# A change to a kernel

A Trainium2 kernel in raw Bass. Each change is traced through the code before it is run; then its result is given, and at the end why.

## The inputs

From the reference program:

~~~python
kernel_name = 'mk_sandwich_d1_jaxref_r4_36eee2'
~~~

The reference program's inputs, by name, type and shape:

~~~text
L0_attn_x: float32 [4, 1024, 512]
L0_attn_w_qkv: float32 [1536, 512]
L0_attn_b_qkv: float32 [1536]
L0_attn_w_out: float32 [512, 512]
L0_attn_b_out: float32 [512]
L0_ffn_gate_w: float32 [512, 1536]
L0_ffn_up_w: float32 [512, 1536]
L0_ffn_down_w: float32 [1536, 512]
L0_ffn_gate_scale: float32 [1536]
L0_ffn_up_scale: float32 [1536]
L0_ffn_down_scale: float32 [512]
~~~

## The kernel

This version passes the check below. Parts that the changes do not touch are left out, as marked.

~~~python
from contextlib import ExitStack
import numpy as np
import concourse.bass as bass
from concourse import mybir
F32 = mybir.dt.float32
F16 = mybir.dt.float16
U32 = mybir.dt.uint32
ALU = mybir.AluOpType
ACT = mybir.ActivationFunctionType
AX = mybir.AxisListType
RMAX = bass.bass_isa.ReduceOp.max
P = 128
D = 512
KT = D // P
I = 1536
IT = I // P
H = 16
DH = D // H
HG = P // DH
TOK = 256
T = TOK // P
# ... lines 22 to 27 left out
SQUARE_FLOOR = 3 * D * 2.0 ** -14
def sandwich(nc, x, w_qkv_t, b_qk, b_v, w_out_t, b_out, gate_w, up_w, down_w, gate_s, up_s, down_s,
             mask_c, decay_q_c, decay_k_c, lam_c, eye_c, out):
    units = x.shape[0] // TOK
    per_seq = 1024 // TOK
    x_u = x.rearrange("(n t p) d -> n p t d", t=T, p=P)
    out_u = out.rearrange("(n t p) d -> n t p d", t=T, p=P)
    with ExitStack() as ctx:
        def sb(name, shape, dt=F32):
            return ctx.enter_context(nc.sbuf_tensor(name, shape, dt))
        def sem(name):
            return ctx.enter_context(nc.semaphore(name))
        wqkv_hi = sb("wqkv_hi", [P, KT, 3 * D], F16)
        wqkv_lo = sb("wqkv_lo", [P, KT, 3 * D], F16)
        wout_hl = sb("wout_hl", [P, 2, KT, D], F16)
        gate_q = sb("gate_q", [P, KT, I], F16)
        up_q = sb("up_q", [P, KT, I], F16)
        down_q = sb("down_q", [P, IT, D], F16)
        mask = sb("mask", [P, H, P])
        decay_q = sb("decay_q", [P, D])
        decay_k = sb("decay_k", [P, D])
        lam = sb("lam", [P, KT, P])
        eye = sb("eye", [P, P])
        bqk = sb("bqk", [P, 2 * KT])
        bv = sb("bv", [P, D])
        bo = sb("bo", [P, D])
        ds_t = sb("ds_t", [P, D])
        gs_t = sb("gs_t", [P, IT])
        us_t = sb("us_t", [P, IT])
        small = sb("small", [P, 64])
        eps_t = sb("eps_t", [P, 2, T])
# ... lines 59 to 64 stand in the diff
        v_hl = sb("v_hl", [P, T, H, 2, DH], F16)
        kd = sb("kd", [P, T, D])
        p32 = sb("p32", [P, 2, D])
        o32 = sb("o32", [P, T, D])
        o_t = sb("o_t", [P, T, 2, KT, P], F16)
        o_scale = sb("o_scale", [P, 5, T])
        y32 = sb("y32", [P, T, D])
        state = sb("state", [P, KT, P])
        state_d = sb("state_d", [P, KT, P])
        x1 = sb("x1", [P, 2, T, D])
        stats = sb("stats", [P, 4, T, 6])
        mv = sb("mv", [P, 4, T, 2])
        rstd = sb("rstd", [P, 4, 2, T])
        att_pool = sb("att_pool", [P, KT * 3 * D])
        stacks = att_pool[:, 0:2 * H * TOK // 2].bitcast(F16).rearrange(
            "p (s h t) -> p s h t", s=2, h=H)
        split = att_pool[:, 2 * H * TOK // 2:KT * 3 * D].bitcast(F16)
# ... lines 82 to 85 left out
        h_hl = ffn_pool[:, 0:3072].bitcast(F16).rearrange("p (s k t) -> p s k t", s=2, k=IT)
# ... lines 87 to 89 left out
        x1_hl = ffn_pool[:, 5632:6656].bitcast(F16).rearrange("p (s k t) -> p s k t", s=2, k=KT)
        f_stage = [ffn_pool[:, n * I:(n + 1) * I] for n in range(3)]
        f_magic = [ffn_pool[:, n * I:(n + 1) * I] for n in (3, 4)]
        wout_stage = x1[:, :].rearrange("p u t d -> p (u t) d")
        bank = [ctx.enter_context(nc.psum_tensor(f"bank{n}", [P, D], F32)) for n in range(8)]
        b_gate, b_up, b_y, b_att = bank[0], bank[1], bank[2], bank[7]
        b_t = [bank[3], bank[4]]
        b_s = [bank[5], bank[6]]
        w_in = [sem(f"w_in{k}") for k in range(KT)]
        bias_in, tab_in, scl_in, wout_in = sem("bias_in"), sem("tab_in"), sem("scl_in"), sem("wout_in")
        f_in = [sem(f"f_in{n}") for n in range(3)]
        chain = sem("chain")
        w_max, w_max_all = sem("w_max"), sem("w_max_all")
        w_hi_d, w_lo_d = sem("w_hi_d"), sem("w_lo_d")
        square_d, square_mm, root_d = sem("square_d"), sem("square_mm"), sem("root_d")
        f_magic_d, f_sum_d, f_q_d = sem("f_magic_d"), sem("f_sum_d"), sem("f_q_d")
        eye_in, w_scale_d = sem("eye_in"), sem("w_scale_d")
# ... lines 107 to 118 stand in the diff
        p_hi_d, o_t_d, silu_d, h_hi_d = sem("p_hi_d"), sem("o_t_d"), sem("silu_d"), sem("h_hi_d")
        x_lo_d, v_d, kd_d, x1_lo_d = sem("x_lo_d"), sem("v_d"), sem("kd_d"), sem("x1_lo_d")
        p_d, carry_d, state_u, o_d, h_d, y_d, y2_d = (sem("p_d"), sem("carry_d"), sem("state_u"), sem("o_d"),
                                                      sem("h_d"), sem("y_d"), sem("y2_d"))
        o_half_d = sem("o_half_d")
        o_max_d, o_exp_d, o_div_d, o_mul_d, o_scaled_d, o_lo_d = (
            sem("o_max_d"), sem("o_exp_d"), sem("o_div_d"), sem("o_mul_d"), sem("o_scaled_d"), sem("o_lo_d"))
        bn_d = [sem(f"bn_d{n}") for n in range(4)]
        mv_d = [sem(f"mv_d{n}") for n in range(4)]
        nrm_d = [sem(f"nrm_d{n}") for n in range(4)]
        qk_lo_d, v_lo_d, p_lo_d, h_lo_d = sem("qk_lo_d"), sem("v_lo_d"), sem("p_lo_d"), sem("h_lo_d")
        state_dec, x1_d, fin_d = sem("state_dec"), sem("x1_d"), sem("fin_d")
        ve_d = [sem(f"ve_d{n}") for n in range(4)]
        rs_d = [sem(f"rs_d{n}") for n in range(4)]
        N_BIAS, N_TAB, N_SCL = 2, 4, 3
        LN_X, LN_Y, LN_X1, LN_Y2 = range(4)
        last = units - 1
# ... lines 136 to 140 left out
        def stage_for(n):
            return f_stage[n % 3] if n < 8 else f_stage[n % 3].rearrange("p (c n) -> p c n", n=D)
# ... lines 143 to 146 left out
        def slots(fori, slot, start, end):
            start()
            slot(1, 1, att=True, nxt=True)
            with fori(0, (units - per_seq) // per_seq) as seq:
                for j in range(2, per_seq + 2):
                    slot(seq * per_seq + j, j % per_seq, att=True, nxt=True)
            for s in range(units - per_seq + 2, units + 1):
                slot(s, s % per_seq, att=s < units, nxt=s < last)
            end()
        def early(s):
            return type(s) is int and s == 1
        def squares(n):
            buf = f_stage[n % 3] if n >= 9 else y32[:, :].rearrange("p t d -> p (t d)")
            return buf.bitcast(F16)[:, 0:I]
        def att_out(half):
            return (b_att, b_y)[half][:, :].rearrange("p (h s d) -> p h s d", s=2, d=DH)
        def heads(s, g):
            return slice(g, H, HG) if type(s) is int and s == 0 else slice(HG * g, HG * (g + 1))
        def by_head(half):
            return half.rearrange("p (h c) -> p h c", h=HG)
        block = ctx.enter_context(nc.Block())
        @block.sync
        def _(sp):
            def start():
                sp.sem_inc(y2_free, 1)
# ... lines 172 to 177 stand in the diff
                                 (decay_k[:, :], decay_k_c), (lam[:, :, :], lam_c)):
                    sp.dma_start(dst, src).then_inc(tab_in, 16)
                sp.dma_start(wout_stage, w_out_t.rearrange("(k p) n -> p k n", p=P)).then_inc(wout_in, 16)
                sp.dma_start(bo[:, :], b_out).then_inc(wout_in, 16)
                sp.dma_start(x_t[:, 1], x_u[1]).then_inc(x_in[1], 16)
# ... lines 183 to 189 stand in the diff
                    sp.wait_ge(qk_lo_d, 4 * n - 2 + 2 * which)
                    for j in range(HG):
                        for r in range(4):
                            sp.dma_start(stacks[DH * r:DH * (r + 1), which, j::HG, :],
                                         qk_hl[DH * j:DH * (j + 1), parts[r], KT * which:KT * (which + 1), :]
                                         ).then_inc(done, 16)
            def store(v, t):
                sp.wait_ge(fin_d, 2 * v + t + 1)
                sp.dma_start(out_u[v, t], y2[:, t]).then_inc(stored, 16)
            def store_last(v):
                store(v, T - 1)
                sp.wait_ge(stored, 16 * T * v + 16 * T)
                sp.sem_inc(y2_free, 1)
            def slot(s, m, att, nxt):
                if nxt:
                    sp.wait_ge(x1_d, 2 * s)
                    sp.dma_start(x_t[:, (m + 1) % 2], x_u[s + 1]).then_inc(x_in[(m + 1) % 2], 16)
# ... lines 207 to 214 stand in the diff
            def start():
                act.dma_start(eye[:, :], eye_c).then_inc(eye_in, 16)
                act.dma_start(bqk[:, :], b_qk).then_inc(bias_in, 16)
                act.dma_start(bv[:, :], b_v).then_inc(bias_in, 16)
                act.dma_start(gs_t[:, :], gate_s).then_inc(scl_in, 16)
                act.dma_start(us_t[:, :], up_s).then_inc(scl_in, 16)
                act.dma_start(ds_t[:, :], down_s).then_inc(scl_in, 16)
                split_x(0)
                act.wait_ge(w_scale_d, 1)
                for k in range(KT):
                    w_hi(wqkv_hi[:, k, 0:2 * D], w_stage[:, k, 0:2 * D])
                w_hi(wqkv_hi[:, :, 2 * D:3 * D], w_stage[:, :, 2 * D:3 * D])
                for i in range(4):
                    front(0, i)
# ... lines 229 to 239 left out
                probs_hi(0, 1, 0)
                square(5)
                probs_hi(0, 1, 1)
                split_x(1)
                square(6)
                front(1, 0)
                front(1, 1)
                square(7)
                front(1, 2)
                front(1, 3)
                square(8)
                out_t(0, 0)
                out_t(0, 1)
                square(9)
# ... lines 254 to 259 stand in the diff
                act.wait_ge(f_q_d, n + 1)
                if 1 <= n <= 8:
                    act.wait_ge(square_mm, n)
                nc.scalar.activation(squares(n), piece_out(n), ACT.Square, scale=SQUARE).then_inc(square_d, 1)
            def front(n, i):
                act.wait_ge(qk_mm, 4 * n + i + 1)
                for j in range(2):
                    o = 2 * i + j
                    ins = nc.scalar.activation(qk[:, o], b_t[i % 2][:, j * TOK:(j + 1) * TOK],
                                               ACT.Identity, bias=bqk[:, o:o + 1])
                ins.then_inc(qk_d, 1)
                if not (type(n) is int and n == 0):
                    act.wait_ge(qk_d, 4 * n + i + 1)
                    nc.scalar.copy(qk_hl[:, 0, 2 * i:2 * i + 2].rearrange("p k t -> p (k t)"),
                                   qk[:, 2 * i:2 * i + 2].rearrange("p k t -> p (k t)")).then_inc(qk_hi_d, 1)
            def v_hi(n):
                for t in range(T):
                    act.wait_ge(v_d, 2 * n + t + 1)
# ... lines 278 to 287 stand in the diff
                for g in range(2 * half, 2 * half + 2):
                    act.wait_ge(p_d, 8 * s + 4 * c + g + 1)
                    nc.scalar.copy(pr_hl[:, 0, heads(s, g)], by_head(p32[:, g % 2])).then_inc(p_hi_d, 1)
            def silu(v, i):
                act.wait_ge(gate_mm, 6 * v + i + 1)
                if i:
                    act.wait_ge(h_d, 6 * v + i)
                for j in range(2):
                    ins = nc.scalar.activation(sil[:, j], b_gate[:, j * TOK:(j + 1) * TOK], ACT.Silu,
                                               scale=gs_t[:, 2 * i + j:2 * i + j + 1])
                ins.then_inc(silu_d, 1)
            def h_hi(v, i):
                act.wait_ge(h_d, 6 * v + i + 1)
                nc.scalar.copy(h_hl[:, 0, 2 * i:2 * i + 2].rearrange("p k t -> p (k t)"),
                               h32[:, i % 2]).then_inc(h_hi_d, 1)
            def out_t(s, c):
                act.wait_ge(o_tr, 2 * s + c + 1)
# ... lines 305 to 314 stand in the diff
                if att:
                    probs_hi(s, 0, 1)
                silu(v, 1)
                h_hi(v, 0)
                silu(v, 2)
                h_hi(v, 1)
                if att:
                    probs_hi(s, 1, 0)
                silu(v, 3)
                h_hi(v, 2)
                if att:
                    probs_hi(s, 1, 1)
                silu(v, 4)
                if nxt:
                    split_x(s + 1)
                h_hi(v, 3)
                silu(v, 5)
                h_hi(v, 4)
                h_hi(v, 5)
                if nxt:
                    front(s + 1, 0)
                    front(s + 1, 1)
                if att:
                    out_t(s, 0)
                    out_t(s, 1)
# ... lines 340 to 360 stand in the diff
                sum_squares(0)
                sum_squares(1)
                transpose_k(0)
                pe.wait_ge(state_0, 1)
                scores(0, 0, 0)
                carry_and_state(0, 0)
                scores(0, 0, 1)
                sum_squares(2)
                attend(0, 0)
                sum_squares(3)
                scores(0, 1, 0)
# ... lines 372 to 379 stand in the diff
                project_qk(1, 1)
                sum_squares(6)
# ... lines 382 to 389 stand in the diff
                project(0, 1)
                project_v(1)
                sum_squares(9)
                transpose_k(1)
                sum_squares(10)
                sum_squares(11)
            def sum_squares(n):
                pe.wait_ge(square_d, n + 1)
                if n == 0:
                    pe.wait_ge(eps_d, 3)
                if n == 8:
                    pe.wait_ge(norms_d, 1)
                for k in range(3):
                    ins = nc.tensor.matmul((b_gate, b_up)[n // 4 % 2][:, :], ones[:, :], squares(n)[:, k * D:(k + 1) * D],
                                           start=(n % 4 == 0 and k == 0), stop=(n % 4 == 3 and k == 2))
# ... lines 405 to 411 stand in the diff
                    if done is up_mm and i:
                        pe.wait_ge(h_d, 6 * v + i)
                    for j in range(2):
                        o = 2 * i + j
                        for k in range(KT):
                            for part in range(2):
                                ins = nc.tensor.matmul(b[:, j * TOK:(j + 1) * TOK], w[:, k, o * P:(o + 1) * P],
                                                       x1_hl[:, part, k], start=(k == 0 and part == 0),
                                                       stop=(k == KT - 1 and part == 1))
                    ins.then_inc(done, 1)
            def down(v, t):
                if t == 0:
                    pe.wait_ge(h_d, 6 * v + 6)
                    pe.wait_ge(h_lo_d, 6 * v + 5)
# ... lines 426 to 434 left out
            def scores(s, c, half):
                first = type(s) is int and s == 0
                if c == 0 and half == 0 and not first:
# ... lines 438 to 440 left out
                for g in range(2 * half, 2 * half + 2):
                    if c or half:
                        pe.wait_ge(p_d, 8 * s + 4 * c + g - 1)
                    for j in range(HG):
# ... lines 445 to 450 left out
                        ins = nc.tensor.matmul(b_s[g % 2][:, j * P:(j + 1) * P], k_t, q_t,
                                               start=True, stop=True)
                    ins.then_inc(score_mm, 1)
            def carry_and_state(s, c):
# ... lines 455 to 458 left out
                if not (c == 0 and type(s) is int and s == 0):
# ... lines 460 to 464 left out
                for g in range(KT):
                    ins = nc.tensor.matmul(b_t[1][:, g * P:(g + 1) * P], kd[:, c, g * P:(g + 1) * P],
                                           v32[:, c, g * P:(g + 1) * P], start=True, stop=True)
                ins.then_inc(state_mm, 1)
            def attend(s, c):
                pe.wait_ge(p_hi_d, 8 * s + 4 * c + 4)
                pe.wait_ge(p_lo_d, 8 * s + 4 * c + 4)
                pe.wait_ge(v_hi_d, 2 * s + c + 1)
                pe.wait_ge(v_lo_d, 2 * s + c + 1)
                if c:
                    pe.wait_ge(o_d, 2 * s + 1)
                for h in range(H):
                    out_h = att_out(h // (H // 2))[:, h % (H // 2)]
                    nc.tensor.matmul(out_h.rearrange("p s d -> p (s d)"), pr_hl[:, 0, h],
# ... lines 479 to 489 stand in the diff
                ins.then_inc(o_tr, 1)
            def project(s, c):
                pe.wait_ge(o_lo_d, 2 * s + c + 1)
                for k in range(KT):
                    for n, (a, b) in enumerate(((0, 0), (0, 1), (1, 0))):
                        ins = nc.tensor.matmul((b_y, b_att)[c][:, :], o_t[:, c, a, k], wout_hl[:, b, k],
                                               start=(k == 0 and n == 0), stop=(k == KT - 1 and n == 2))
# ... lines 497 to 503 stand in the diff
                    pe.wait_ge((carry_d, state_u)[i], 2 * n)
                for j in range(2):
                    o = 2 * i + j
                    for k in range(KT):
                        if first and i == 0 and j == 0:
                            pe.wait_ge(w_hi_d, k + 1)
                            pe.wait_ge(w_lo_d, k + 1)
                        for q, (a, b) in enumerate(((0, 0), (0, 1), (1, 0))):
                            ins = nc.tensor.matmul(b_t[i % 2][:, j * TOK:(j + 1) * TOK],
                                                   (wqkv_hi, wqkv_lo)[a][:, k, o * P:(o + 1) * P],
                                                   x_hl[:, b, k], start=(k == 0 and q == 0),
                                                   stop=(k == KT - 1 and q == 2))
                ins.then_inc(qk_mm, 1)
            def project_v(n):
                if type(n) is int and n == 0:
                    pe.wait_ge(w_hi_d, KT + 1)
                    pe.wait_ge(w_lo_d, KT + 1)
                for t in range(T):
                    pe.wait_ge(qk_d, 4 * n + 3 + t)
                    for k in range(KT):
                        for q, (a, b) in enumerate(((0, 0), (0, 1), (1, 0))):
                            ins = nc.tensor.matmul(b_t[t][:, :], x_hl[:, b, k, t * P:(t + 1) * P],
                                                   (wqkv_hi, wqkv_lo)[a][:, k, 2 * D:3 * D],
                                                   start=(k == 0 and q == 0), stop=(k == KT - 1 and q == 2))
                    ins.then_inc(v_mm, 1)
            def transpose_k(n):
                for c in range(T):
                    pe.wait_ge(v_d, 2 * n + c + 1)
                    for g in range(KT):
                        ins = nc.tensor.transpose(b_t[c][:, g * P:(g + 1) * P],
                                                  qk[:, KT + g, c * P:(c + 1) * P], eye[:, :])
# ... lines 535 to 547 stand in the diff
                gate_up(v, 0)
                if att:
                    scores(s, 0, 1)
                gate_up(v, 1)
                gate_up(v, 2)
                if att:
                    attend(s, 0)
                    scores(s, 1, 0)
                gate_up(v, 3)
                if att:
# ... lines 558 to 566 stand in the diff
                if att and nxt:
                    attend(s, 1)
                if nxt:
# ... lines 570 to 577 stand in the diff
                if att:
                    project(s, 0)
                if att and not nxt:
                    project(s, 1)
                down(v, 0)
                if att and nxt:
                    project(s, 1)
                if nxt:
                    project_v(s + 1)
                down(v, 1)
                if nxt:
                    transpose_k(s + 1)
            slots(pe.Fori, slot, start, lambda: None)
        @block.gpsimd
        def _(pool):
# ... lines 593 to 598 left out
            def inverse_std_x(n):
                pool.wait_ge(mv_d[LN_X], 2 * n + 2)
                inverse_std(LN_X, n + 1, slice(0, T))
            def start():
# ... lines 603 to 638 left out
                pool.wait_ge(norms_d, 2)
# ... lines 640 to 651 left out
            def h_lo(v, i):
                pool.wait_ge(h_hi_d, 6 * v + i + 1)
                nc.gpsimd.tensor_tensor(h_hl[:, 1, 2 * i:2 * i + 2].rearrange("p k t -> p (k t)"), h32[:, i % 2],
                                        h_hl[:, 0, 2 * i:2 * i + 2].rearrange("p k t -> p (k t)"),
                                        ALU.subtract).then_inc(h_lo_d, 1)
            def state_decay(s, c):
                if not (c == 0 and type(s) is int and s == 0):
# ... lines 659 to 661 left out
            def probs_lo(s, c, half):
                for g in range(2 * half, 2 * half + 2):
                    pool.wait_ge(p_hi_d, 8 * s + 4 * c + g + 1)
                    nc.gpsimd.tensor_tensor(pr_hl[:, 1, heads(s, g)], by_head(p32[:, g % 2]),
                                            pr_hl[:, 0, heads(s, g)], ALU.subtract).then_inc(p_lo_d, 1)
            def qk_lo(n, i):
                pool.wait_ge(qk_hi_d, 4 * n + i - 3)
                nc.gpsimd.tensor_tensor(qk_hl[:, 1, 2 * i:2 * i + 2].rearrange("p k t -> p (k t)"),
                                        qk[:, 2 * i:2 * i + 2].rearrange("p k t -> p (k t)"),
                                        qk_hl[:, 0, 2 * i:2 * i + 2].rearrange("p k t -> p (k t)"),
                                        ALU.subtract).then_inc(qk_lo_d, 1)
            def v_lo(n):
                for t in range(T):
                    pool.wait_ge(v_hi_d, 2 * n + t + 1)
                    nc.gpsimd.tensor_tensor(v_hl[:, t, :, 1], v32[:, t].rearrange("p (h d) -> p h d", h=H),
                                            v_hl[:, t, :, 0], ALU.subtract).then_inc(v_lo_d, 1)
# ... lines 678 to 680 left out
            def residual(s, m, t):
                pool.wait_ge(nrm_d[LN_Y], 2 * s + t + 1)
                nc.gpsimd.tensor_tensor(x1[:, m % 2, t], x_t[:, m % 2, t], y32[:, t], ALU.add).then_inc(x1_d, 1)
            def x1_inverse_std(s, t):
                pool.wait_ge(mv_d[LN_X1], 2 * s + t + 1)
                inverse_std(LN_X1, 2 * s + t + 1, slice(t, t + 1))
# ... lines 687 to 689 left out
            def final(v, par, t):
                pool.wait_ge(nrm_d[LN_Y2], 2 * v + t + 1)
                nc.gpsimd.tensor_tensor(y2[:, t], x1[:, par, t], y2[:, t], ALU.add).then_inc(fin_d, 1)
            def slot(s, m, att, nxt):
                v = s - 1
                if att:
# ... lines 696 to 699 left out
                if att:
# ... lines 701 to 705 left out
                if nxt:
                    inverse_std_x(s + 1)
                if att:
                    state_decay(s, 1)
                h_lo(v, 2)
                if att:
# ... lines 712 to 715 left out
                if nxt:
                    for i in range(4):
                        qk_lo(s + 1, i)
                if att and not nxt:
# ... lines 720 to 724 left out
                for t in range(T):
                    if att and nxt:
# ... lines 727 to 732 left out
                if nxt:
                    v_lo(s + 1)
            def end():
                y2_inverse_std(last, 1)
                final(last, last % 2, 1)
            slots(pool.Fori, slot, start, end)
        @block.vector
        def _(dve):
# ... lines 741 to 750 left out
            def prepare_qkv():
# ... lines 752 to 769 left out
                w_lo(0, wqkv_lo[:, 0, 0:2 * D], wqkv_hi[:, 0, 0:2 * D], w_stage[:, 0, 0:2 * D])
                w_lo(1, wqkv_lo[:, 1, 0:2 * D], wqkv_hi[:, 1, 0:2 * D], w_stage[:, 1, 0:2 * D])
                for k in range(2, KT):
                    w_lo(k, wqkv_lo[:, k, 0:2 * D], wqkv_hi[:, k, 0:2 * D], w_stage[:, k, 0:2 * D])
# ... lines 774 to 777 left out
            def w_lo(n, lo, hi, src):
                dve.wait_ge(w_hi_d, n + 1)
                nc.vector.scalar_tensor_tensor(out=lo, in0=src, scalar=col(11), in1=hi, op0=ALU.mult,
                                               op1=ALU.subtract).then_inc(w_lo_d, 1)
# ... lines 782 to 789 left out
            def rounded(n):
                dve.wait_ge(f_sum_d, n + 1)
                nc.vector.tensor_tensor(piece_out(n), f_stage[n % 3], f_magic[n % 2], ALU.subtract
# ... lines 793 to 804 left out
            def split_wout():
                dve.wait_ge(wout_hi_d, 1)
                nc.vector.scalar_tensor_tensor(out=wout_hl[:, 1], in0=wout_stage, scalar=col(18),
                                               in1=wout_hl[:, 0], op0=ALU.mult, op1=ALU.subtract
                                               ).then_inc(wout_lo_d, 1)
            def norms(w):
# ... lines 811 to 816 left out
                ins.then_inc(norms_d, 1)
            def scale_h():
# ... lines 819 to 821 left out
                link(nc.vector.scalar_tensor_tensor(out=col(54), in0=col(52), scalar=D / SQUARE ** 2, in1=col(53),
# ... lines 823 to 827 left out
            def flag_down():
                dve.wait_ge(norms_d, 3)
# ... lines 830 to 832 left out
            def moments(ln, val, src, t):
                nc.vector.bn_stats(stats[:, ln, t], src).then_inc(bn_d[ln], 1)
                dve.wait_ge(bn_d[ln], val)
                dve.sem_inc(bn_seen, 1)
                nc.vector.bn_aggr(mv[:, ln, t], stats[:, ln, t]).then_inc(mv_d[ln], 1)
            def normalise(ln, dst, src, t):
                nc.vector.tensor_scalar(dst, src, mv[:, ln, t, 0:1], rstd[:, ln, 1, t:t + 1], ALU.subtract,
                                        ALU.mult).then_inc(nrm_d[ln], 1)
            def moments_x(n, par):
                dve.wait_ge(x_in[par], 8 * (n - par) + 16)
                for t in range(T):
                    moments(LN_X, 2 * n + t + 1, x_t[:, par, t], t)
            def normalise_x(n, par):
                dve.wait_ge(rs_d[LN_X], n + 1)
# ... lines 847 to 857 stand in the diff
                prepare_qkv()
                quant(0)
                w_lo(KT, wqkv_lo[:, :, 2 * D:3 * D], wqkv_hi[:, :, 2 * D:3 * D], w_stage[:, :, 2 * D:3 * D])
                quant(1)
                quant(2)
                for t in range(T):
                    v_sum(0, t)
                quant(3)
                dve.wait_ge(wout_in, 32)
                dve.wait_ge(scl_in, 16 * N_SCL)
                nc.vector.tensor_reduce(col(21), gs_t[:, :], AX.X, ALU.max, apply_absolute_value=True)
                nc.vector.tensor_reduce(col(22), us_t[:, :], AX.X, ALU.max, apply_absolute_value=True)
                nc.vector.tensor_reduce(col(20), wout_stage.rearrange("p k n -> p (k n)"), AX.X, ALU.max,
                                        apply_absolute_value=True).then_inc(wout_max, 1)
# ... lines 872 to 895 left out
                split_wout()
                o_lo(0)
                quant(9)
                norms(1)
                dve.wait_ge(square_mm, 9)
                y_moments(0, 0)
                y_moments(0, 1)
                quant(10)
                y_normalise(0, 0)
                y_normalise(0, 1)
                v_sum(1, 0)
                x1_moments(0, 0, 0)
                v_sum(1, 1)
                x1_moments(0, 0, 1)
# ... lines 910 to 915 stand in the diff
                norms(2)
            def masked(s, c, half):
                for g in range(2 * half, 2 * half + 2):
                    dve.wait_ge(score_mm, 8 * s + 4 * c + g + 1)
                    if not (type(s) is int and s == 0 and c == 0 and g < 2):
                        dve.wait_ge(p_lo_d, 8 * s + 4 * c + g - 1)
                    nc.vector.tensor_tensor(by_head(p32[:, g % 2]), by_head(b_s[g % 2][:, :]),
                                            mask[:, heads(s, g)], ALU.mult).then_inc(p_d, 1)
            def product(v, i):
                dve.wait_ge(up_mm, 6 * v + i + 1)
                dve.wait_ge(silu_d, 6 * v + i + 1)
                if i >= 2:
                    dve.wait_ge(h_lo_d, 6 * v + i - 1)
                for j in range(2):
                    ins = nc.vector.scalar_tensor_tensor(out=h32[:, i % 2, j * TOK:(j + 1) * TOK],
                                                         in0=b_up[:, j * TOK:(j + 1) * TOK],
# ... lines 932 to 948 left out
            def out_sum(s, c):
                dve.wait_ge(att_mm, 2 * s + c + 1)
                dve.wait_ge(carry_d, 2 * s + c + 1)
                for part, done in ((0, o_half_d), (1, o_d)):
                    if part:
                        dve.wait_ge(o_half_d, 2 * s + c + 1)
                    for half in range(2):
                        o = o32[:, c, half * D // 2:(half + 1) * D // 2].rearrange("p (h d) -> p h d", d=DH)
                        ins = nc.vector.tensor_tensor(o, att_out(half)[:, :, part], o, ALU.add)
                    ins.then_inc(done, 1)
            def o_max(s, c):
                dve.wait_ge(o_d, 2 * s + c + 1)
                dve.sem_inc(bn_seen, 1)
# ... lines 962 to 977 left out
            def o_lo(s):
                for c in range(T):
                    dve.wait_ge(o_t_d, 2 * s + c + 1)
                    nc.vector.tensor_tensor(o_t[:, c, 1].rearrange("p k c -> p (k c)"), b_s[c][:, :],
                                            o_t[:, c, 0].rearrange("p k c -> p (k c)"), ALU.subtract
                                            ).then_inc(o_lo_d, 1)
            def v_sum(n, t):
                dve.wait_ge(v_mm, 2 * n + t + 1)
                nc.vector.tensor_tensor(v32[:, t], b_t[t][:, :], bv[:, :], ALU.add).then_inc(v_d, 1)
            def k_decay(n, c):
                dve.wait_ge(k_tr, 2 * n + c + 1)
                nc.vector.tensor_tensor(kd[:, c], b_t[c][:, :], decay_k[:, :], ALU.mult).then_inc(kd_d, 1)
            def y_moments(s, t):
                first = type(s) is int and s == 0
# ... lines 992 to 994 left out
                nc.vector.scalar_tensor_tensor(out=y32[:, t], in0=(b_y, b_att)[t][:, :], scalar=o_scale[:, 4, t:t + 1],
# ... lines 996 to 1001 left out
            def x1_moments(s, m, t):
                dve.wait_ge(x1_d, 2 * s + t + 1)
                moments(LN_X1, 2 * s + t + 1, x1[:, m % 2, t], t)
            def x1_normalise(s, m, t):
                dve.wait_ge(rs_d[LN_X1], 2 * s + t + 1)
                normalise(LN_X1, nrm[:, t], x1[:, m % 2, t], t)
            def y2_scale(v, t):
                dve.wait_ge(down_mm, 2 * v + t + 1)
                dve.wait_ge(y2_free, v + 1)
                nc.vector.tensor_tensor(y2[:, t], (b_gate, b_up)[t][:, :], ds_t[:, :], ALU.mult
                                        ).then_inc(y2_d, 1)
            def y2_moments(v, t):
                dve.wait_ge(y2_d, 2 * v + t + 1)
                moments(LN_Y2, 2 * v + t + 1, y2[:, t], t)
            def y2_normalise(v, t):
                dve.wait_ge(rs_d[LN_Y2], 2 * v + t + 1)
# ... lines 1018 to 1029 stand in the diff
                if early(s):
                    flag_down()
                else:
                    y2_moments(s - 2, 1)
                product(v, 0)
                if att:
                    masked(s, 0, 1)
                if not early(s):
                    y2_normalise(s - 2, 1)
                product(v, 1)
                if nxt:
                    moments_x(s + 1, (m + 1) % 2)
                product(v, 2)
                if att:
                    out_sum(s, 0)
                    masked(s, 1, 0)
                if nxt:
                    normalise_x(s + 1, (m + 1) % 2)
                product(v, 3)
                if att:
                    o_max(s, 0)
                if att:
# ... lines 1052 to 1054 left out
                if nxt:
                    x_lo(s + 1)
                if nxt:
                    product(v, 5)
                if att:
                    out_sum(s, 1)
                    o_max(s, 1)
                    scale_o(s)
                if not nxt:
                    product(v, 5)
                if att:
                    o_lo(s)
                if att and not nxt:
                    for t in range(T):
                        y_moments(s, t)
                    for t in range(T):
                        y_normalise(s, t)
                    for t in range(T):
# ... lines 1073 to 1083 stand in the diff
                if att and nxt:
                    y_moments(s, 1)
                    y_normalise(s, 1)
                    v_sum(s + 1, 0)
# ... lines 1088 to 1093 stand in the diff
                        k_decay(s + 1, c)
            def end():
                y2_moments(last, 1)
                y2_normalise(last, 1)
            slots(dve.Fori, slot, start, end)
def constants():
    first = 2.0 ** (-2.0 ** (-(np.log2(H) - 3)))
    slopes = np.array([first ** (i + 1) for i in range(H)], dtype=np.float32)
    lam = np.exp(-slopes).astype(np.float64)
    pos = np.arange(P, dtype=np.float64)
    diff = pos[None, :] - pos[:, None]
    mask = np.where(diff[:, None, :] >= 0, lam[None, :, None] ** np.maximum(diff, 0.0)[:, None, :], 0.0)
    per_channel = np.repeat(lam, DH)
    rows = (lam ** P).reshape(H // HG, HG).repeat(DH, axis=1).T
    return {
# ... lines 1109 to 1112 left out
        "eye_c": np.eye(P),
    }
def kernel(L0_attn_x, L0_attn_w_qkv, L0_attn_b_qkv, L0_attn_w_out, L0_attn_b_out, L0_ffn_gate_w, L0_ffn_up_w,
           L0_ffn_down_w, L0_ffn_gate_scale, L0_ffn_up_scale, L0_ffn_down_scale):
    import concourse.bacc as bacc
# ... lines 1118 to 1122 left out
    x = np.asarray(L0_attn_x)
    b_qkv = np.asarray(L0_attn_b_qkv)
    laid = {
        "x": x.reshape(-1, D),
        "w_qkv_t": np.asarray(L0_attn_w_qkv).T,
        "b_qk": columns(b_qkv[:2 * D]),
        "b_v": rows(b_qkv[2 * D:]),
        "w_out_t": np.asarray(L0_attn_w_out).T,
        "b_out": rows(np.asarray(L0_attn_b_out)),
        "gate_w": np.asarray(L0_ffn_gate_w),
        "up_w": np.asarray(L0_ffn_up_w),
        "down_w": np.asarray(L0_ffn_down_w),
        "gate_s": columns(np.asarray(L0_ffn_gate_scale)),
        "up_s": columns(np.asarray(L0_ffn_up_scale)),
# ... lines 1137 to 1143 stand in the diff
        arrays[f"in_{name}"] = a
        args[name] = nc.dram_tensor(f"in_{name}", a.shape, mybir.dt.from_np(a.dtype), kind="ExternalInput").ap()
    args["out"] = nc.dram_tensor("out_x", (x.shape[0] * x.shape[1], D), F32, kind="ExternalOutput").ap()
    sandwich(nc, **args)
    r = run_bass_kernel_spmd(nc, [arrays], core_ids=[0])
    return r.results[0]["out_x"].reshape(x.shape)
~~~

## The check

Each version is built for the chip and then run in the instruction-level simulator with its race detector on. The run must end, and the outputs must be finite and agree with the reference within bounds. A version can fail by a data race, a semaphore race, a deadlock, NaN or inf, wrong values, a read of memory that it has not written, or a refusal by the build. The simulator fills memory that was never written with NaN and refuses most reads of bytes that still belong to an earlier tile.

## Change 1, to the kernel above

~~~diff
--- before.py
+++ after.py
@@ -59,6 +59,7 @@
         ones = sb("ones", [P, P], F16)
         x_t = sb("x_t", [P, 2, T, D])
         nrm = sb("nrm", [P, T, D])
+        nrm_hl = sb("nrm_hl", [P, T, 2, D], F16)
         x_hl = sb("x_hl", [P, 2, KT, TOK], F16)
         qk = sb("qk", [P, 2 * KT, TOK])
         v32 = sb("v32", [P, T, D])
@@ -107,12 +108,13 @@
         norms_d = sem("norms_d")
         wout_max, wout_max_all, wout_scale_d = sem("wout_max"), sem("wout_max_all"), sem("wout_scale_d")
         wout_hi_d, wout_lo_d = sem("wout_hi_d"), sem("wout_lo_d")
-        bn_seen = sem("bn_seen")
+        bn_seen, turn_seen = sem("bn_seen"), sem("turn_seen")
         state_0, eps_d = sem("state_0"), sem("eps_d")
         x_in = [sem("x_in0"), sem("x_in1")]
         y2_free = sem("y2_free")
         q_stacked, k_stacked, stored = sem("q_stacked"), sem("k_stacked"), sem("stored")
-        x_tr, qk_mm, v_mm, x1_tr, k_tr = sem("x_tr"), sem("qk_mm"), sem("v_mm"), sem("x1_tr"), sem("k_tr")
+        x_turned, x1_turned = sem("x_turned"), sem("x1_turned")
+        qk_mm, v_mm, k_tr = sem("qk_mm"), sem("v_mm"), sem("k_tr")
         score_mm, carry_mm, state_mm, att_mm = sem("score_mm"), sem("carry_mm"), sem("state_mm"), sem("att_mm")
         o_tr, out_mm, gate_mm, up_mm, down_mm = sem("o_tr"), sem("out_mm"), sem("gate_mm"), sem("up_mm"), sem("down_mm")
         x_hi_d, qk_d, qk_hi_d, v_hi_d, x1_hi_d = sem("x_hi_d"), sem("qk_d"), sem("qk_hi_d"), sem("v_hi_d"), sem("x1_hi_d")
@@ -172,6 +174,8 @@
                 sp.dma_start(x_t[:, 0], x_u[0]).then_inc(x_in[0], 16)
                 for k in range(KT):
                     sp.dma_start(w_stage[:, k], w_qkv_t[k * P:(k + 1) * P, :]).then_inc(w_in[k], 16)
+                for t in range(T):
+                    turn_x(0, t)
                 for n in range(3):
                     sp.dma_start(stage_for(n), piece_in(n)).then_inc(f_in[n], 16)
                 for dst, src in ((mask[:, :, :], mask_c), (decay_q[:, :], decay_q_c),
@@ -183,7 +187,24 @@
                 for n in range(3, 12):
                     sp.wait_ge(f_q_d, n - 2)
                     sp.dma_start(stage_for(n), piece_in(n)).then_inc(f_in[n % 3], 16)
+                    if n == 8:
+                        for t in range(T):
+                            turn_x(1, t)
                 stack(1)
+                for t in range(T):
+                    turn_x1(0, t)
+            def turned(half, t):
+                return half[:, :, :, t * P:(t + 1) * P].rearrange("p s k c -> p (s k) c")
+            def turn_x(n, t):
+                sp.wait_ge(x_lo_d, 2 * n + t + 1)
+                sp.sem_inc(turn_seen, 1)
+                sp.dma_start_transpose(turned(x_hl, t), nrm_hl[:, t].rearrange("p s d -> p (s d)")
+                                       ).then_inc(x_turned, 16)
+            def turn_x1(v, t):
+                sp.wait_ge(x1_lo_d, 2 * v + t + 1)
+                sp.sem_inc(turn_seen, 1)
+                sp.dma_start_transpose(turned(x1_hl, t), nrm_hl[:, t].rearrange("p s d -> p (s d)")
+                                       ).then_inc(x1_turned, 16)
             def stack(n):
                 for which, done, parts in ((0, q_stacked, (0, 1, 0, 1)), (1, k_stacked, (0, 0, 1, 1))):
                     sp.wait_ge(qk_hi_d, 4 * n - 2 + 2 * which)
@@ -207,8 +228,16 @@
                 if not early(s):
                     store_last(s - 2)
                 if nxt:
+                    for t in range(T):
+                        turn_x(s + 1, t)
                     stack(s + 1)
+                if att:
+                    turn_x1(s, 0)
+                if att and not nxt:
+                    turn_x1(s, 1)
                 store(s - 1, 0)
+                if att and nxt:
+                    turn_x1(s, 1)
             slots(sp.Fori, slot, start, lambda: store_last(last))
         @block.scalar
         def _(act):
@@ -254,6 +283,8 @@
                 v_hi(1)
                 square(10)
                 square(11)
+                for t in range(T):
+                    split_x1(0, t)
             def w_hi(dst, src):
                 nc.scalar.activation(dst, src, ACT.Copy, scale=small[:, 11:12]).then_inc(w_hi_d, 1)
             def square(n):
@@ -278,10 +309,17 @@
                     nc.scalar.copy(v_hl[:, t, :, 0], v32[:, t].rearrange("p (h d) -> p h d", h=H)
                                    ).then_inc(v_hi_d, 1)
             def split_x(n):
-                for j in range(2):
-                    act.wait_ge(x_tr, 2 * n + j + 1)
-                    nc.scalar.copy(x_hl[:, 0, 2 * j:2 * j + 2].rearrange("p k t -> p (k t)"),
-                                   b_s[j][:, :]).then_inc(x_hi_d, 1)
+                if not (type(n) is int and n < 2):
+                    act.wait_ge(x1_turned, 32 * n - 32)
+                elif n == 1:
+                    act.wait_ge(x_turned, 32)
+                for t in range(T):
+                    act.wait_ge(nrm_d[LN_X], 2 * n + t + 1)
+                    nc.scalar.copy(nrm_hl[:, t, 0], nrm[:, t]).then_inc(x_hi_d, 1)
+            def split_x1(v, t):
+                act.wait_ge(x_turned, 32 * v + (64 if type(v) is not int or v < last else 32))
+                act.wait_ge(nrm_d[LN_X1], 2 * v + t + 1)
+                nc.scalar.copy(nrm_hl[:, t, 0], nrm[:, t]).then_inc(x1_hi_d, 1)
             def probs_hi(s, c, half):
                 if c and half == 0:
                     act.wait_ge(att_mm, 2 * s + 1)
@@ -305,10 +343,6 @@
                 nc.scalar.copy(o_t[:, c, 0].rearrange("p k c -> p (k c)"), b_s[c][:, :]).then_inc(o_t_d, 1)
             def slot(s, m, att, nxt):
                 v = s - 1
-                for j in range(2):
-                    act.wait_ge(x1_tr, 2 * v + j + 1)
-                    nc.scalar.copy(x1_hl[:, 0, 2 * j:2 * j + 2].rearrange("p k t -> p (k t)"),
-                                   (b_y, b_att)[j][:, :]).then_inc(x1_hi_d, 1)
                 if att:
                     probs_hi(s, 0, 0)
                 silu(v, 0)
@@ -340,21 +374,17 @@
                 if nxt:
                     front(s + 1, 2)
                     front(s + 1, 3)
+                if att:
+                    split_x1(s, 0)
+                if nxt:
                     v_hi(s + 1)
+                if att:
+                    split_x1(s, 1)
             slots(act.Fori, slot, start, lambda: None)
         @block.tensor
         def _(pe):
-            def transpose_x(n):
-                pe.wait_ge(nrm_d[LN_X], 2 * n + 2)
-                for j in range(2):
-                    for kk in range(2):
-                        for t in range(T):
-                            ins = nc.tensor.transpose(b_s[j][:, kk * TOK + t * P:kk * TOK + (t + 1) * P],
-                                                      nrm[:, t, (2 * j + kk) * P:(2 * j + kk + 1) * P], eye[:, :])
-                    ins.then_inc(x_tr, 1)
             def start():
                 pe.wait_ge(eye_in, 16)
-                transpose_x(0)
                 for i in range(4):
                     project_qk(0, i)
                 project_v(0)
@@ -372,8 +402,6 @@
                 scores(0, 1, 1)
                 sum_squares(4)
                 carry_and_state(0, 1)
-                pe.wait_ge(p_d, 8)
-                transpose_x(1)
                 sum_squares(5)
                 attend(0, 1)
                 project_qk(1, 0)
@@ -382,8 +410,8 @@
                 project_qk(1, 2)
                 project_qk(1, 3)
                 sum_squares(7)
-                transpose_o(0, 0, True)
-                transpose_o(0, 1, True)
+                transpose_o(0, 0)
+                transpose_o(0, 1)
                 sum_squares(8)
                 pe.wait_ge(wout_lo_d, 1)
                 project(0, 0)
@@ -405,7 +433,11 @@
                 ins.then_inc(square_mm, 1)
             def gate_up(v, i):
                 if i == 0:
-                    pe.wait_ge(x1_lo_d, 2 * v + 2)
+                    if type(v) is int and v == 0:
+                        pe.wait_ge(norms_d, 3)
+                    else:
+                        pe.wait_ge(y2_d, 2 * v)
+                    pe.wait_ge(x1_turned, 32 * v + 32)
                 else:
                     pe.wait_ge(silu_d, 6 * v + i)
                 for w, b, done in ((gate_q, b_gate, gate_mm), (up_q, b_up, up_mm)):
@@ -479,11 +511,9 @@
                                      v_hl[:, c, h].rearrange("p s d -> p (s d)"), start=True, stop=False)
                     ins = nc.tensor.matmul(out_h[:, 0], pr_hl[:, 1, h], v_hl[:, c, h, 0], start=False, stop=True)
                 ins.then_inc(att_mm, 1)
-            def transpose_o(s, c, nxt):
+            def transpose_o(s, c):
                 pe.wait_ge(o_scaled_d, 2 * s + c + 1)
-                if nxt:
-                    pe.wait_ge(x_lo_d, 2 * s + 4)
-                elif c == 0:
+                if c == 0:
                     pe.wait_ge(p_d, 8 * s + 8)
                 for k in range(KT):
                     ins = nc.tensor.transpose(b_s[c][:, k * P:(k + 1) * P], o32[:, c, k * P:(k + 1) * P], eye[:, :])
@@ -497,7 +527,7 @@
                 ins.then_inc(out_mm, 1)
             def project_qk(n, i):
                 first = type(n) is int and n == 0
-                pe.wait_ge(x_lo_d, 2 * n + 2)
+                pe.wait_ge(x_turned, 32 * n + 32)
                 if i >= 2:
                     pe.wait_ge(qk_d, 4 * n + i - 1)
                 elif not first:
@@ -535,13 +565,6 @@
                     ins.then_inc(k_tr, 1)
             def slot(s, m, att, nxt):
                 v = s - 1
-                pe.wait_ge(nrm_d[LN_X1], 2 * v + 2)
-                for j in range(2):
-                    for kk in range(2):
-                        for t in range(T):
-                            ins = nc.tensor.transpose((b_y, b_att)[j][:, kk * TOK + t * P:kk * TOK + (t + 1) * P],
-                                                      nrm[:, t, (2 * j + kk) * P:(2 * j + kk + 1) * P], eye[:, :])
-                    ins.then_inc(x1_tr, 1)
                 if att:
                     scores(s, 0, 0)
                     carry_and_state(s, 0)
@@ -558,9 +581,6 @@
                     scores(s, 1, 1)
                     carry_and_state(s, 1)
                 gate_up(v, 4)
-                if nxt:
-                    pe.wait_ge(p_d, 8 * s + 8)
-                    transpose_x(s + 1)
                 if att and not nxt:
                     attend(s, 1)
                 gate_up(v, 5)
@@ -570,8 +590,8 @@
                     project_qk(s + 1, 0)
                     project_qk(s + 1, 1)
                 if att:
-                    transpose_o(s, 0, nxt)
-                    transpose_o(s, 1, nxt)
+                    transpose_o(s, 0)
+                    transpose_o(s, 1)
                 if nxt:
                     project_qk(s + 1, 2)
                     project_qk(s + 1, 3)
@@ -847,11 +867,14 @@
                 for t in range(T):
                     normalise(LN_X, nrm[:, t], x_t[:, par, t], t)
             def x_lo(n):
-                for j in range(2):
-                    dve.wait_ge(x_hi_d, 2 * n + j + 1)
-                    nc.vector.tensor_tensor(x_hl[:, 1, 2 * j:2 * j + 2].rearrange("p k t -> p (k t)"), b_s[j][:, :],
-                                            x_hl[:, 0, 2 * j:2 * j + 2].rearrange("p k t -> p (k t)"),
-                                            ALU.subtract).then_inc(x_lo_d, 1)
+                for t in range(T):
+                    dve.wait_ge(x_hi_d, 2 * n + t + 1)
+                    nc.vector.tensor_tensor(nrm_hl[:, t, 1], nrm[:, t], nrm_hl[:, t, 0], ALU.subtract
+                                            ).then_inc(x_lo_d, 1)
+            def x1_lo(v, t):
+                dve.wait_ge(x1_hi_d, 2 * v + t + 1)
+                nc.vector.tensor_tensor(nrm_hl[:, t, 1], nrm[:, t], nrm_hl[:, t, 0], ALU.subtract
+                                        ).then_inc(x1_lo_d, 1)
             def start():
                 moments_x(0, 0)
                 normalise_x(0, 0)
@@ -910,6 +933,8 @@
                 x1_normalise(0, 0, 0)
                 quant(11)
                 x1_normalise(0, 0, 1)
+                x1_lo(0, 0)
+                x1_lo(0, 1)
                 scale_h()
                 k_decay(1, 0)
                 k_decay(1, 1)
@@ -1018,12 +1043,6 @@
                 normalise(LN_Y2, y2[:, t], y2[:, t], t)
             def slot(s, m, att, nxt):
                 v = s - 1
-                for j in range(2):
-                    dve.wait_ge(x1_hi_d, 2 * v + j + 1)
-                    nc.vector.tensor_tensor(x1_hl[:, 1, 2 * j:2 * j + 2].rearrange("p k t -> p (k t)"),
-                                            (b_y, b_att)[j][:, :],
-                                            x1_hl[:, 0, 2 * j:2 * j + 2].rearrange("p k t -> p (k t)"),
-                                            ALU.subtract).then_inc(x1_lo_d, 1)
                 if att:
                     masked(s, 0, 0)
                     carry_and_state(s, 0, m)
@@ -1073,11 +1092,13 @@
                         x1_moments(s, m, t)
                     for t in range(T):
                         x1_normalise(s, m, t)
+                        x1_lo(s, t)
                 elif att:
                     y_moments(s, 0)
                     y_normalise(s, 0)
                     x1_moments(s, m, 0)
                     x1_normalise(s, m, 0)
+                    x1_lo(s, 0)
                 y2_scale(v, 0)
                 y2_moments(v, 0)
                 y2_normalise(v, 0)
@@ -1088,6 +1109,7 @@
                     x1_moments(s, m, 1)
                     v_sum(s + 1, 1)
                     x1_normalise(s, m, 1)
+                    x1_lo(s, 1)
                 y2_scale(v, 1)
                 if nxt:
                     for c in range(T):
@@ -1137,7 +1159,7 @@
         "down_s": rows(np.asarray(L0_ffn_down_scale)),
     }
     laid.update({name: a.astype(np.float32) for name, a in constants().items()})
-    nc = bacc.Bacc("TRN2", target_bir_lowering=False, num_devices=1)
+    nc = bacc.Bacc("TRN2", target_bir_lowering=False, num_devices=1, dynamic_dma_scratch_size=4096)
     arrays, args = {}, {}
     for name, a in laid.items():
         a = np.ascontiguousarray(a)
~~~

### Trace

1. Hunks in order.
   - `nrm_hl` [P,T,2,D] F16 is added.
   - Semaphores `turn_seen`, `x_turned`, `x1_turned` come; `x_tr`, `x1_tr` go.
   - SP gains `turn_x`, `turn_x1`: transposing DMAs from `nrm_hl` to `x_hl`, `x1_hl`.
   - ACT: `split_x` now fills `nrm_hl[:, t, 0]`; `split_x1` is added; the slot-top copies from `b_y`, `b_att` go.
   - PE: `transpose_x` and the x1 transposes go, with waits on `nrm_d[LN_X]`, `nrm_d[LN_X1]` and `p_d`. `gate_up`, `project_qk` and `transpose_o` get other waits.
   - DVE: `x_lo` and `x1_lo` write `nrm_hl[:, t, 1]`.
   - The builder gets `dynamic_dma_scratch_size=4096`.

2. Space. `nrm_hl` is 2·2·512·2 = 4096 B. Five 12288 B weights make 61440; through `small`, `eps_t` and `ones` it is 91280; x_t 8192, nrm 4096, nrm_hl 4096, x_hl 4096, qk 8192, v32 4096 give 124048; v_hl to `o_scale` 144568; y32, state pair, x1 and statistics 161272; `att_pool` 24576 gives 185848. `ffn_pool` reaches at least 5·1536 floats = 30720 B, giving 216568. With a 16384 B scratch the limit is about 212,800, and the old total of 212472 just fits. With 4096 B scratch it is about 225,100, so the new total fits by about 8.5 KB. Hidden allocations are not visible, but the old margin leaves them almost nothing. All printed DMAs come from SP or ACT, whose descriptors are not placed in that scratch.

3. Are the transposes legal and right? Source `nrm_hl[:, t]` is [128,1024] of 2-byte elements in SBUF. Destination `[:, :, :, t*P:(t+1)*P]` merges s (stride 1024) and k (stride 256) into 8 blocks, [128,8,128]. Block s·4+k holds source columns s·512+k·128 onward, so `x_hl[p, s, k, tP+c]` is half s of `nrm[c, k·128+p]`, what the old transpose produced. The Trainium skill's DMA page asks for HWDGE, SBUF destination, 2-byte dtype, partitions a multiple of 16 and 32-byte alignment. All hold; `x1_hl` starts at byte 22528 of the pool. The same page warns of silent corruption from two transposing streams; all these transposes issue from SP, one stream.

4. Counts on `nrm_hl`, whose reader is now a DMA. Each x unit and each x1 unit adds 32. `split_x(1)` waits `x_turned` 32 (unit 0). `split_x1(0,0)` waits 64 (units 0 and 1). `split_x(2)` waits `x1_turned` 32. Middle s=5: `split_x(6)` waits x1_turned 160, units 0 to 4; `split_x1(5,·)` waits x_turned 224, units 0 to 6. At s=last there is no next x, and the bound is `32 * v + 32`. Exact each time. DVE writes the low half only after `x_hi_d` or `x1_hi_d`, hence after ACT's wait.

5. Can an increment of a later DMA satisfy an earlier wait? A pair's wait needs all 32. The next pair is issued after `x_lo_d`/`x1_lo_d`, which follows ACT's wait for the other turn, itself downstream of the matmuls that consumed the earlier turn. No partial count is used.

6. `nrm` reuse. `x1_normalise` follows `x_lo(s+1)` on DVE, which waited for ACT's copies. `normalise_x(s+1)` follows `x1_lo(s-1,1)`, which waited `x1_hi_d`. ACT's reads are finished, and DVE's own reads come before the `bn_aggr` whose `mv_d` leads through Pool to the `rs_d` that DVE waits for.

7. Is `x_hl` overwritten under PE? `turn_x(s+1)` waits for `x_lo(s+1)` on DVE, which comes after `v_sum(s,1)` and its `v_mm`. For the start, ACT's `probs_hi(0,1,1)` before `split_x(1)` also needs scores that PE issues after `project_v(0)`. PE completes in order, so the old reads are over.

8. Is `x1_hl` overwritten under `gate_up(v,5)`? `x1_lo(s,0)` follows `y_moments(s,0)`, which needs `project(s,0)`, later on PE than `gate_up(v,5)`. At the start `x1_hl` at floats 5632 to 6656 overlaps both `f_magic` buffers. ACT passes `square(11)`, hence `f_q_d` 12, before `split_x1(0,t)`; that reaches SP through `x1_hi_d` and `x1_lo_d`. The last magic read is ordered.

9. PSUM after the removed waits. `b_s`: `transpose_o` now waits `p_d` 8s+8, so every `masked` read of both banks is done. The next `scores` follow `project(s,1)`, which waited `o_lo_d` 2s+2. `b_gate`/`b_up`: `gate_up(v,0)` waits `y2_d` 2v, both reads of unit v−1, and for v=0 `norms_d` 3. `b_y`/`b_att`: `attend(s,0)` follows `gate_up(v,0)`, whose `x1_turned` 32v+32 implies `x1_lo(v,1)` and so `y_moments(v,1)`. The carry bank and waits are in left-out lines.

10. Old slot-top waits also protected other buffers. `probs_hi(s,0,0)` overwrites `pr_hl`: ACT has passed `split_x1(s-1,1)`, which depends on `project(s-1,·)`, after `attend(s-1,1)`. `silu(v,0)` overwrites `sil`: `gate_mm` follows the turned wait, downstream of `product(v-1,5)`. `h_hi` goes through `up_mm`, after the previous `down`.

11. Deadlock, middle slot. SP: `turn_x(s+1)`, `stack(s+1)`, `turn_x1(s,0)`, `store(s-1,0)`, `turn_x1(s,1)`. ACT: `front` 2 and 3, `split_x1(s,0)`, `v_hi`, `split_x1(s,1)`. DVE: `x1_lo(s,0)`, y2 work, `v_sum(s+1,0)`, `v_sum(s+1,1)`, `x1_normalise(s,1)`, `x1_lo(s,1)`. `v_hi` needs both v_sums, which precede the low half that waits on ACT. PE runs projections 2 and 3 before `project(s,0)`. `store(s-1,0)` needs only half 0 of down. No cycle. In the last attention slot both turns precede the store, and ACT needs no v.

12. Deadlock at start. SP stops at n=8 for `x_lo(1)`, with piece 8 already requested. DVE must run `x_lo(1)` before `o_lo(0)`, since `transpose_o` follows `project_qk(1,·)`, and `quant(9)` is printed after `o_lo(0)`. So DVE likely does not want piece 9 first; where it first waits for that piece is in left-out lines. Pool's order there is left out, and it could matter. `x_lo(0)` must lie in `prepare_qkv`, before `quant(0)`; `turn_x(0)` ahead of the piece loads is met if it also comes before DVE's first wait for a piece. Later `norms(2)` after `k_decay(1,·)` needs only PE work already queued; `gate_up(0,0)` waits for it after everything in `start`.

13. Weighing. Counts, layout, space and reuse close on printed lines. The riskiest access is the SP transpose into `x1_hl`, closed by `sp.wait_ge(x1_lo_d, 2 * v + t + 1)` with ACT's earlier `square(11)` wait. Remaining risk lies in the unseen Pool order around piece 9 and the carry waits. The forecast is a pass.

Verdict before the run: it passes the check (chance of passing: 77 in 100).

### Result

The version passed the check. It also gave the right result on a Trainium2 chip.

## Why change 1 passed

A near version failed with a data race:

~~~text
PsumBankConflict: PSUM bank conflict (core 0): PE WRITE(bank0) and the earlier DVE READ(bank0) both use PSUM bank 0, partitions 0-31, and nothing orders them: the earlier instruction is DVE instruction #156 and engine PE is only synchronized with DVE instructions through #155.
Prior Instruction I-7691 : DVE TensorReduce wait:S[square_mm]>=12 out=[dt.float32@small_set+26:[[64, 128], [1, 1]]] in=[dt.float32@bank0_set:[[512, 128], [1, 512]]] op=AluOpType.max axis=AxisListType.X  update:S[norms_d]++1
[cut]
~~~

From that version to this one:

~~~diff
--- before.py
+++ after.py
@@ -434,4 +434,8 @@
             def gate_up(v, i):
                 if i == 0:
+                    if type(v) is int and v == 0:
+                        pe.wait_ge(norms_d, 3)
+                    else:
+                        pe.wait_ge(y2_d, 2 * v)
                     pe.wait_ge(x1_turned, 32 * v + 32)
                 else:
~~~

The place that could break is PSUM reuse at `gate_up(v, 0)`. PE rewrites `b_gate` (bank 0) and `b_up` (bank 1), which DVE may still be reading. `gate_up(v, 0)` no longer waits for `x1_lo` work at the head of DVE's slot, behind those reads. In `start`, `x1_lo(0, 0)` and `x1_lo(0, 1)` now run before `norms(2)`. In an interior slot, `x1_lo(s, 1)` runs before `y2_scale(v, 1)`. So `x1_turned` at 32v+32 says nothing about the last DVE read.

The near version lacks the branch with `pe.wait_ge(norms_d, 3)` and `pe.wait_ge(y2_d, 2 * v)`. Its message pairs a PE write of bank 0 with DVE TensorReduce I-7691. That instruction waits `square_mm` at 12 and increments `norms_d`. PE was synchronized with DVE only through #155, while the read is #156. The wait for `norms_d` 3 orders exactly that read. For v above 0, `y2_d` 2v covers both `y2_scale` reads of unit v−1; a version lacking only that wait was not run.

The message states the checker's rule. The Trainium skill's PSUM page gives the chip's: two engines on one bank and quadrant at once collide. The near version on a chip: not run.

The trace in hindsight. The forecast was right. Step 9 decided it: it names `norms_d` 3 for v=0 and `y2_d` 2v otherwise as what protects `b_gate` and `b_up`. It does not say that moving `x1_lo` ahead of `norms(2)` made the `norms_d` 3 wait necessary. Step 3's "All hold" on 32-byte alignment rested on the offset inside the pool; the base address is not printed. Steps 2, 9 and 12 left open the hidden allocations, the carry waits and Pool's order around piece 9. The simulator pass settles these for the checker, and the chip run gave the right result.

To carry over. When a producer moves earlier in an engine's queue, list what its semaphore used to cover by queue order, PSUM reads above all. Then check that each rewriting engine has a wait that covers the last such read, in the start code and in the loop.
